# A change to a kernel

A Trainium2 kernel in raw Bass. Each change is traced through the code before it is run; then its result is given, and at the end why.

## The inputs

From the reference program:

~~~python
kernel_name = 'mk_flamingo_gated_d2_seqx_r4_7fe27d'
~~~

The reference program's inputs, by name, type and shape:

~~~text
x: float32 [32, 100, 256]
ctx_1024: float32 [32, 361, 256]
g_xattn: float32 [2]
g_ffn: float32 [2]
L0_xattn_Q_weight: float32 [256, 256]
L0_xattn_K_weight: float32 [256, 256]
L0_xattn_V_weight: float32 [256, 256]
L0_xattn_Q_A: float32 [16, 256]
L0_xattn_Q_B: float32 [256, 16]
L0_xattn_K_A: float32 [16, 256]
L0_xattn_K_B: float32 [256, 16]
L0_xattn_V_A: float32 [16, 256]
L0_xattn_V_B: float32 [256, 16]
L0_xattn_O_weight: float32 [256, 256]
L0_ffn_gate_w: float32 [8, 256]
L0_ffn_gate_b: float32 [8]
L0_ffn_w1: float32 [8, 1024, 256]
L0_ffn_b1: float32 [8, 1024]
L0_ffn_w2: float32 [8, 256, 1024]
L0_ffn_b2: float32 [8, 256]
L1_ffn_w1: float32 [1024, 256]
L1_ffn_b1: float32 [1024]
L1_ffn_w2: float32 [256, 1024]
L1_ffn_b2: float32 [256]
L1_ffn_gamma: float32 [256]
L1_ffn_beta: float32 [256]
~~~

## The kernel

This version passes the check below. Parts that the changes do not touch are left out, as marked.

~~~python
from contextlib import ExitStack
import concourse.bass as bass
from concourse import mybir
F32 = mybir.dt.float32
BF16 = mybir.dt.bfloat16
I32 = mybir.dt.int32
U32 = mybir.dt.uint32
ALU = mybir.AluOpType
ACT = mybir.ActivationFunctionType
AX = mybir.AxisListType.X
P = 128
B, S, D = 32, 100, 256
SK = 361
R = 16
E, HID = 8, 1024
KC = D // P
HC = HID // P
KEYS = [(0, 128), (128, 128), (256, SK - 256)]
TAIL = KEYS[2][1]
NTOK = B * S
SLOTS = 32
ROW = D + 1
QC = 4
QW = KC * HID // QC
U = 4
NG = B // U
CTX = KC * SK + 2 * D + D
EPS = 1e-5
MAGIC = 12582912.0
FLOOR = 1.0 / 256 - 0.5
def flamingo_kernel(nc, x, ctx_pack, ctx_tail, small, w_qk, w_vo, low, gateT, w1m, b1m, w2m, b2m, w1l, b1l, w2l, b2l, gamma, beta, out):
    rows_dram = nc.dram_tensor("token_rows", [NTOK, ROW], F32, kind="Internal").ap()
    y_dram = nc.dram_tensor("slot_outputs", [SLOTS * P, D], F32, kind="Internal").ap()
    rows_by_batch = rows_dram.rearrange("(b p) c -> p b c", p=S)
    with ExitStack() as stack:
        def sb(name, shape, dt=F32):
            return stack.enter_context(nc.sbuf_tensor(name, shape, dt))
        def sem(name):
            return stack.enter_context(nc.semaphore(name))
        def sems(name, n):
            return [sem(f"{name}{i}") for i in range(n)]
        X = sb("X", [P, B, D])
# ... lines 43 to 46 left out
        WK = sb("WK", [P, 4096])
# ... lines 48 to 60 left out
        MN = sb("MN", [P, 2 * KC * D])
# ... lines 62 to 77 left out
        tg = sb("tg", [P, 4])
# ... lines 79 to 81 left out
        pmagic = sb("pmagic", [P, 1])
# ... lines 83 to 86 left out
        st = sb("st", [P, 2, 6])
        mvA = sb("mvA", [P, U, 2])
        mvB = sb("mvB", [P, U, 2])
        veA = sb("veA", [P, U])
        veB = sb("veB", [P, U])
        rsA = sb("rsA", [P, U])
        rsB = sb("rsB", [P, U])
# ... lines 94 to 101 left out
        OH = sb("OH", [P, E, B], BF16)
# ... lines 103 to 113 left out
        nbA = sb("nbA", [P, U])
        amh = sb("amh", [P, U, 3])
        amx = sb("amx", [P, U, 3])
        inv1 = sb("inv1", [P, U])
# ... lines 118 to 129 left out
        EW = KC * HID
# ... lines 131 to 136 left out
        M, N = view(MN, 0, KC, D), view(MN, KC * D, KC, D)
# ... lines 138 to 140 left out
        le = view(WK, 3072 + 3 * E * B, SLOTS, E)
        xs = view(WK, 0, 2, ROW)
        xsw = view(WK, 516, D)
        xsT = view(WK, 772, KC, P)
        w1s = [view(WK, 1028, HID), view(MN, 0, HID)]
        hT = view(WK, 2052, HC, P)
        ysb = view(WK, 3076, 2, D)
        b1s = view(WK, 3588, 2, HC)
        ring3 = [W1A[:, r * CTX:(r + 1) * CTX] for r in range(U)]
        at = [0]
        def work3(*shape, dt=F32):
            n = 1
            for d in shape:
                n *= d
            v = view(W2A, at[0], *shape, dt=dt)
            at[0] += (n if dt == F32 else n // 2) + 7 & ~7
            return v
        yg = work3(2, D)
        xn3 = work3(D)
        xn3T = work3(KC, S)
        s1T = work3(3, S)
        h0 = work3(D)
        xq = work3(D)
        xqT = work3(KC, S, dt=BF16)
        hb = work3(HID)
        hg = work3(2, HID)
        hq = work3(HID)
        hqT = work3(HC, S, dt=BF16)
        osb = work3(2, D)
        gamma_bc = work3(D)
        beta_bc = work3(D)
        b1_bc = work3(HID)
        b2raw_bc = work3(D)
        gb2_bc = work3(D)
        PS = stack.enter_context(nc.psum_tensor("PS", [P, 8, 512], F32))
        def bank(i, n):
            return PS[:, i, 0:n]
        consts_set = sem("consts_set")
        pool_seq = sem("pool_seq")
        qk_in, vo_in, low_in, b2_in = sem("qk_in"), sem("vo_in"), sem("low_in"), sem("b2_in")
        small_in = sem("small_in")
        lraw_in = sem("lraw_in")
        x_in0, x_in1, x_in2 = sem("x_in0"), sem("x_in1"), sem("x_in2")
# ... lines 184 to 204 left out
        ctx3_in, bc_in, gb2_seq = sems("ctx3_in", U), sem("bc_in"), sem("gb2_seq")
        pos_set, yg_in = sem("pos_set"), sems("yg_in", 2)
        x2_ready, stat3_seq, mv3_ready, rstd3_ready, nb3_ready = sem("x2_ready"), sem("stat3_seq"), sem("mv3_ready"), sem("rstd3_ready"), sem("nb3_ready")
        xn3_ready, t31_done, xn3T_ready = sem("xn3_ready"), sem("t31_done"), sem("xn3T_ready")
        s1_done, s1T_ready, o1_done, x3_seq, mv4_ready, rstd4_ready, xb_ready = sem("s1_done"), sem("s1T_ready"), sem("o1_done"), sem("x3_seq"), sem("mv4_ready"), sem("rstd4_ready"), sem("xb_ready")
        pool_v3, pool_v4 = sem("pool_v3"), sem("pool_v4")
        inv1_ready, inv2_ready = sem("inv1_ready"), sem("inv2_ready")
        x_seq, h_seq = sem("x_seq"), sem("h_seq")
        xq_ready, tq_done, xqT_ready, f1_done, hb_ready, gelu_done = sem("xq_ready"), sem("tq_done"), sem("xqT_ready"), sem("f1_done"), sem("hb_ready"), sem("gelu_done")
# ... lines 214 to 217 left out
        def ge(eng, s, v):
            if not (isinstance(v, int) and v <= 0):
                eng.wait_ge(s, v)
        def ge_alone(eng, s, v):
            ge(eng, s, v)
            if not isinstance(v, int):
                eng.sem_inc(carrier[eng.engine], 1)
        def behind(g, j, lag, unroll, total):
            q, r = divmod(j - lag, unroll)
            g = g + q
            if isinstance(g, int) and not 0 <= g < total // unroll:
                return None
            return unroll * g + r, g, r
        def steps(eng, step, unroll, total, ends=1):
            for g in range(ends):
                for j in range(unroll):
                    step(g, j)
            with eng.Fori(ends, total // unroll) as g:
                for j in range(unroll):
                    step(g, j)
            for g in range(total // unroll, total // unroll + ends):
                for j in range(unroll):
                    step(g, j)
        block = stack.enter_context(nc.Block())
        @block.sync
        def _(sp):
            def load_x(b0, b1, s_in):
                sp.dma_start(X[0:S, b0:b1, :], x[b0:b1].rearrange("b p d -> p b d")).then_inc(s_in, 16)
# ... lines 246 to 248 left out
            def load_ctx(buf, s_in, b):
                sp.dma_start(buf[:, 0:CTX - D], ctx_pack[b]).then_inc(s_in, 16)
                sp.dma_start(buf[0:TAIL, CTX - D:CTX], ctx_tail[b]).then_inc(s_in, 16)
            def step(g, j):
# ... lines 253 to 267 left out
                if it := behind(g, j, 8, U, B):
                    if it[2] == U - 1:
                        store_weights(it[1])
            def store_weights(bg):
                ge(sp, route_done, bg + 1)
                sp.dma_start(rows_by_batch[:, bass.ds(U * bg, U), D:ROW], w_tab[0:S, bass.ds(U * bg, U)].unsqueeze(2),
                             allow_slow_non_contiguous=True).then_inc(w_stored, 16)
            for g in range(2):
                for j in range(U):
# ... lines 277 to 295 left out
            def store_y(g, j):
                if it := behind(g, j, 1, 2, SLOTS):
                    s, _, r = it
                    ge(sp, y_ready, s + 1)
                    sp.dma_start(y_dram[bass.ds(s * P, P), :], ysb[:, r, :]).then_inc(y_stored[r], 16)
            steps(sp, store_y, 2, SLOTS)
            sp.wait_ge(h1_done, SLOTS)
            def step3(g, j):
                if it := behind(g, j, 0, U, B):
                    b, _, r = it
                    ge(sp, o1_done, b - U + 1)
                    load_ctx(ring3[r], ctx3_in[r], b)
                if it := behind(g, j, 7, U, B):
                    b, _, r = it
                    ge(sp, out_ready, b + 1)
                    sp.dma_start(out[b], osb[0:S, r % 2, :]).then_inc(out_stored[r % 2], 16)
                if isinstance(g, int) and (g, j) == (0, U - 1):
                    sp.wait_ge(y_done, SLOTS)
                    for v, src in ((gamma_bc, gamma), (beta_bc, beta), (b1_bc, b1l), (b2raw_bc, b2l)):
                        sp.dma_start(v, src.partition_broadcast(P)).then_inc(bc_in, 16)
            steps(sp, step3, U, B, ends=2)
            for s in out_stored:
# ... lines 318 to 324 left out
        def _(pool):
            gp = nc.gpsimd
            gp.memset(ident[:, :], 0.0).then_inc(pool_seq, 1)
            gp.memset(tri[:, :], 1.0).then_inc(pool_seq, 1)
            gp.memset(nhalf[:, :], -0.5).then_inc(consts_set, 1)
            gp.memset(eps_t[:, :], EPS).then_inc(consts_set, 1)
            pool.wait_ge(pool_seq, 2)
            gp.affine_select(out=ident[:, :], in_=ident[:, :], compare_op=ALU.not_equal, fill=1.0, base=0,
                             pattern=[[-1, P]], channel_multiplier=1).then_inc(consts_set, 1)
            gp.affine_select(out=tri[:, :], in_=tri[:, :], compare_op=ALU.is_gt, fill=0.0, base=0,
                             pattern=[[1, P]], channel_multiplier=-1).then_inc(consts_set, 1)
            gp.memset(ones_b[:, :], 1.0).then_inc(consts_set, 1)
            gp.memset(ones_f[:, :], 1.0).then_inc(consts_set, 1)
            gp.memset(nmagic[:, :], -MAGIC).then_inc(consts_set, 1)
            gp.memset(pmagic[:, :], MAGIC).then_inc(consts_set, 1)
            gp.memset(zeros[:, :], 0.0).then_inc(consts_set, 1)
            gp.iota(iota_row[:, :], [[1, P]], base=0, channel_multiplier=0,
                    allow_small_or_imprecise_dtypes=True).then_inc(consts_set, 1)
            gp.iota(iota_b[:, :], [[1, P]], base=0, channel_multiplier=0,
                    allow_small_or_imprecise_dtypes=True).then_inc(consts_set, 1)
            gp.iota(batch_no[:, :, :], [[1, B], [0, SLOTS]], base=0, channel_multiplier=0,
                    allow_small_or_imprecise_dtypes=True).then_inc(consts_set, 1)
            gp.iota(part_no[:, :], [[0, 1]], base=0, channel_multiplier=1,
                    allow_small_or_imprecise_dtypes=True).then_inc(consts_set, 1)
            gp.iota(rev[:, :], [[-1, E]], base=E, channel_multiplier=0,
                    allow_small_or_imprecise_dtypes=True).then_inc(consts_set, 1)
            pool.wait_ge(consts_set, CONSTS)
            def rstd(b, r, mv_ready, mv, ve, rs, ve_done, ready):
                ge(pool, mv_ready, b + 1)
                gp.tensor_tensor(ve[0:S, r:r + 1], mv[0:S, r, 1:2], eps_t[0:S, :], ALU.add).then_inc(ve_done, 1)
                ge(pool, ve_done, b + 1)
                gp.tensor_tensor(rs[0:S, r:r + 1], ve[0:S, r:r + 1], nhalf[0:S, :], ALU.pow).then_inc(ready, 1)
            def step1(g, j):
                if it := behind(g, j, 0, U, B):
                    rstd(it[0], it[2], mv1_ready, mvA, veA, rsA, pool_v1, rstd1_ready)
                if it := behind(g, j, 3, U, B):
                    rstd(it[0], it[2], mv2_ready, mvB, veB, rsB, pool_v2, rstd2_ready)
            steps(pool, step1, U, B)
            pool.wait_ge(tok_ready, 1)
            for s in xn2_stored:
                pool.wait_ge(s, 16 * B // 2)
            pool.wait_ge(w_stored, 16 * NG)
            def gather_rows(g, j):
                if it := behind(g, j, 0, 2, SLOTS):
                    s, _, r = it
                    ge(pool, xsw_ready, s - 1)
                    gp.tensor_copy(idx_c[:, r:r + 1], tok_u[:, bass.ds(s, 1)]).then_inc(idx_set, 1)
                    ge_alone(pool, idx_set, s + 1)
                    gp.indirect_dma_start(xs[:, r, :], None, rows_dram,
                                          bass.IndirectOffsetOnAxis(idx_c[:, r:r + 1], 0)).then_inc(xs_in[r], 16)
            steps(pool, gather_rows, 2, SLOTS)
            for s in y_stored:
                pool.wait_ge(s, 16 * SLOTS // 2)
            def step3(g, j):
                if it := behind(g, j, 0, U, B):
                    b, _, r = it
                    ge(pool, x2_ready, b - 1)
                    gp.tensor_copy(idx_c[0:S, r % 2:r % 2 + 1], pos_u[0:S, bass.ds(b, 1)]).then_inc(pos_set, 1)
                    ge_alone(pool, pos_set, b + 1)
                    gp.indirect_dma_start(yg[0:S, r % 2, :], None, y_dram,
                                          bass.IndirectOffsetOnAxis(idx_c[0:S, r % 2:r % 2 + 1], 0)).then_inc(yg_in[r % 2], 16)
                if it := behind(g, j, 4, U, B):
                    b, _, r = it
                    ge_alone(pool, x_seq, 5 * b + 4)
                    gp.tensor_scalar(inv1[0:S, r:r + 1], amx[0:S, r, 1:2], wdq[0:S, 0:1], 1.0, ALU.mult, ALU.mult).then_inc(inv1_ready, 1)
                if it := behind(g, j, 1, U, B):
                    b, bg, r = it
                    ge_alone(pool, yg_in[r % 2], 16 * (2 * bg + r // 2 + 1))
                    gp.tensor_tensor(X[0:S, b, :], X[0:S, b, :], yg[0:S, r % 2, :], ALU.add).then_inc(x2_ready, 1)
                if it := behind(g, j, 3, U, B):
                    b, _, r = it
                    ge_alone(pool, mv4_ready, b + 1)
                    gp.tensor_scalar(veB[0:S, r:r + 1], mvB[0:S, r, 1:2], 1.0 + EPS, EPS * EPS, ALU.mult, ALU.add).then_inc(pool_v4, 1)
                    ge(pool, pool_v4, b + 1)
                    gp.tensor_tensor(rsB[0:S, r:r + 1], veB[0:S, r:r + 1], nhalf[0:S, :], ALU.pow).then_inc(rstd4_ready, 1)
                    if isinstance(b, int) and b == 0:
                        pool.wait_ge(gb2_seq, 1)
                    ge_alone(pool, x_seq, 5 * b + 1)
                    gp.tensor_tensor(X[0:S, b, :], X[0:S, b, :], gb2_bc[0:S, :], ALU.add).then_inc(xb_ready, 1)
                if it := behind(g, j, 1, U, B):
                    b, _, r = it
                    rstd(b, r, mv3_ready, mvA, veA, rsA, pool_v3, rstd3_ready)
                    ge_alone(pool, rstd3_ready, b + 1)
                    gp.tensor_scalar(nbA[0:S, r:r + 1], rsA[0:S, r:r + 1], mvA[0:S, r, 0:1], -1.0, ALU.mult, ALU.mult).then_inc(nb3_ready, 1)
                if it := behind(g, j, 6, U, B):
                    b, _, r = it
                    ge_alone(pool, h_seq, 3 * b + 2)
                    gp.tensor_scalar(inv2[0:S, r:r + 1], amh[0:S, r, 1:2], wdq[0:S, 1:2], 1.0, ALU.mult, ALU.mult).then_inc(inv2_ready, 1)
            steps(pool, step3, U, B, ends=2)
        @block.tensor
        def _(pe):
            mm = nc.tensor.matmul
            pe.wait_ge(low_in, 16)
            for i in range(3):
                for f in range(KC):
                    last = mm(PS[:, i, f * D:(f + 1) * D], low_sb[:, i, 1, f * P:(f + 1) * P], low_sb[:, i, 0, :],
                              start=(f == 0), stop=(f == KC - 1), skip_group_check=True)
                last.then_inc(low_done, 1)
            def weight_product(i, a, b):
                pe.wait_ge(eff_done, 2 + i)
                for c in range(KC):
                    for f in range(KC):
                        last = mm(bank(4 + 2 * i + c, D), a[:, f, c * P:(c + 1) * P], b[:, f, :], start=(f == 0), stop=(f == KC - 1))
                last.then_inc(prod_done, 1)
            weight_product(0, eff_q, eff_k)
            pe.wait_ge(consts_set, CONSTS)
            def transposes(b_, src, n_rows, n):
                for c in range(n):
                    last = nc.tensor.transpose(PS[:, b_, c * n_rows:(c + 1) * n_rows],
                                               src[0:n_rows, c * P:(c + 1) * P], ident[0:n_rows, 0:n_rows])
                return last
            def step1(g, j):
# ... lines 437 to 496 left out
                if isinstance(g, int) and (g, j) == (1, 1):
                    pe.wait_ge(wsum_ready, 2 * QC)
                    pe.wait_ge(logit_done, 2)
                    mm(PS[:, 7, 64:64 + 2 * QC], ones_f[:, :], wstat[:, :], start=True, stop=True).then_inc(wsum_done, 1)
            for g in range(2):
                for j in range(U):
# ... lines 503 to 510 left out
            oh = OH[0:S, :, :].rearrange("p e b -> p (e b)")
            mm(PS[:, 1, 0:E * B], ones_b[0:S, :], oh, start=True, stop=True).then_inc(count_done, 1)
            mm(PS[0:S, 0, 0:E * B], tri[0:S, 0:S], oh, start=True, stop=True).then_inc(count_done, 1)
            for b in range(B):
                if b % 8 == 0:
# ... lines 516 to 545 left out
            def step3(g, j):
                if it := behind(g, j, 2, U, B):
                    b, _, r = it
                    ge(pe, xn3_ready, b + 1)
                    transposes(0, xn3, S, KC).then_inc(t31_done, 1)
                if it := behind(g, j, 4, U, B):
                    b, _, r = it
                    ge(pe, xq_ready, b + 1)
                    ge(pe, x3_seq, min(2 * b + 3, 2 * B) if isinstance(b, int) else 2 * b + 3)
                    transposes(2, xq, S, KC).then_inc(tq_done, 1)
                if it := behind(g, j, 2, U, B):
                    b, bg, r = it
                    ge(pe, xn3T_ready, b + 1)
                    ge(pe, ctx3_in[r], 32 * (bg + 1))
                    for k, (k0, kn) in enumerate(KEYS):
                        for c in range(KC):
                            last = mm(PS[0:kn, 1, k * S:(k + 1) * S], ring3[r][:, c * SK + k0:c * SK + k0 + kn], xn3T[:, c, :],
                                      start=(c == 0), stop=(c == KC - 1))
                    last.then_inc(s1_done, 1)
                if it := behind(g, j, 7, U, B):
                    b, _, r = it
                    ge(pe, hqT_ready, b + 1)
                    ge(pe, out_ready, b)
                    for c in range(HC):
                        last = mm(PS[0:S, 3, 0:D], hqT[:, c, :], w2q[:, c, :], start=(c == 0), stop=(c == HC - 1))
                    last.then_inc(f2_done, 1)
                if it := behind(g, j, 2, U, B):
                    b, _, r = it
                    ge(pe, s1T_ready, b + 1)
                    ge(pe, x3_seq, 2 * b - 1)
                    for k, (k0, kn) in enumerate(KEYS):
                        last = mm(PS[0:S, 2, 0:D], s1T[0:kn, k, :], ring3[r][0:kn, KC * SK + k * D:KC * SK + (k + 1) * D],
                                  start=(k == 0), stop=(k == 2))
                    last.then_inc(o1_done, 1)
                if it := behind(g, j, 4, U, B):
                    b, _, r = it
                    ge(pe, xqT_ready, b + 1)
                    ge(pe, hb_ready, b)
                    for half in range(2):
                        for k in range(KC):
                            last = mm(PS[0:S, 4 + half, :], xqT[:, k, :], w1q[:, k, half * 512:(half + 1) * 512],
                                      start=(k == 0), stop=(k == KC - 1))
                    last.then_inc(f1_done, 1)
                if it := behind(g, j, 6, U, B):
                    b, _, r = it
                    ge(pe, hq_ready, b + 1)
                    for c in range(HC):
                        last = nc.tensor.transpose(PS[:, 6 + c // 4, c % 4 * S:(c % 4 + 1) * S], hq[0:S, c * P:(c + 1) * P], ident[0:S, 0:S])
                    last.then_inc(th_done, 1)
            steps(pe, step3, U, B, ends=2)
        @block.scalar
        def _(act):
            def copy(dst, src, **kw):
                return nc.scalar.activation(dst, src, ACT.Copy, **kw)
            def flat(ap):
                return ap.rearrange("p a b -> p (a b)")
            def weight_chunk(g, j, i):
# ... lines 603 to 618 left out
            act.wait_ge(small_in, 16 * 2)
            nc.scalar.activation(tg[:, :], small_bc[:, 0:4], ACT.Tanh).then_inc(tanh_done, 1)
            def product_out(i, dst, scale):
                act.wait_ge(prod_done, i + 1)
                for c in range(KC):
                    copy(dst[:, c, :], bank(4 + 2 * i + c, D), scale=scale).then_inc(mn_ready, 1)
            product_out(0, M, D ** -0.5)
            def step1(g, j):
                if it := behind(g, j, 3, U, B):
                    ge(act, tt_done, it[0] + 1)
                    copy(flat(tT[:, :, :]), bank(4, KC * S)).then_inc(tt_ready, 1)
                weight_chunk(g, j, 0)
                if it := behind(g, j, 1, U, B):
                    ge(act, q_done, it[0] + 1)
                    copy(flat(qT[:, :, :]), bank(1, KC * S)).then_inc(q_ready, 1)
                if it := behind(g, j, 2, U, B):
                    ge(act, t2_done, it[0] + 1)
# ... lines 636 to 638 left out
                if it := behind(g, j, 4, U, B):
                    ge(act, t3_done, it[0] + 1)
                    copy(flat(xn2T[:, :, :]), bank(6, KC * S)).then_inc(xn2T_ready, 1)
                if it := behind(g, j, 8, U, B + U):
                    if it[2] == 0:
                        ge(act, route_seq, LINKS * it[1] + 2)
                        nc.scalar.activation(rt[0:S, 1, :], rt[0:S, 0, :], ACT.Exp).then_inc(rexp_done, 1)
                if it := behind(g, j, 0, U, B):
                    ge(act, t1_done, it[0] + 1)
                    copy(flat(xnT[:, :, :]), bank(0, KC * S)).then_inc(xnT_ready, 1)
                weight_chunk(g, j, 2)
                if it := behind(g, j, 1, U, B):
# ... lines 651 to 666 left out
            def step2(g, j):
                if it := behind(g, j, 1, 2, SLOTS):
                    s, _, r = it
                    ge(act, b1_ready, s + 1)
                    ge(act, h0_done, s + 1)
                    for c in range(HC // 2):
                        last = nc.scalar.activation(hT[:, c, :], PS[:, 0, c * P:(c + 1) * P], ACT.Relu, bias=b1s[:, r, c:c + 1])
                    last.then_inc(hT0_ready, 1)
                if it := behind(g, j, 0, 2, SLOTS):
                    ge(act, x_done, it[0] + 1)
                    copy(flat(xsT[:, :, :]), bank(5, D)).then_inc(xsT_ready, 1)
            steps(act, step2, 2, SLOTS)
            def step3(g, j):
                if it := behind(g, j, 2, U, B):
                    b, _, r = it
                    ge(act, t31_done, b)
                    ge_alone(act, nb3_ready, b + 1)
                    nc.scalar.activation(xn3[0:S, :], X[0:S, b, :], ACT.Identity, bias=nbA[0:S, r:r + 1],
                                         scale=rsA[0:S, r:r + 1]).then_inc(xn3_ready, 1)
                if it := behind(g, j, 4, U, B):
                    b, _, r = it
                    ge(act, x_seq, 5 * b + 5)
                    nc.scalar.activation(xq[0:S, :], h0[0:S, :], ACT.Identity, bias=pmagic[0:S, :],
                                         scale=amx[0:S, r, 2:3]).then_inc(xq_ready, 1)
                if it := behind(g, j, 2, U, B):
                    ge(act, t31_done, it[0] + 1)
                    copy(flat(xn3T[:, :, :]), bank(0, KC * S)).then_inc(xn3T_ready, 1)
                if it := behind(g, j, 7, U, B):
                    b, _, r = it
                    ge(act, th_done, b + 1)
                    nc.scalar.activation(hqT[:, :, :].rearrange("p (u c) b -> p u (c b)", u=2), PS[:, 6:8, 0:4 * S],
                                         ACT.Identity, bias=nmagic[:, :]).then_inc(hqT_ready, 1)
                if it := behind(g, j, 4, U, B):
                    b, _, r = it
                    ge(act, tq_done, b + 1)
                    nc.scalar.activation(flat(xqT[:, :, :]), bank(2, KC * S),
                                         ACT.Identity, bias=nmagic[:, :]).then_inc(xqT_ready, 1)
                if it := behind(g, j, 2, U, B):
                    ge(act, s1_done, it[0] + 1)
                    copy(flat(s1T[:, 0:2, :]), bank(1, 2 * S), scale=1.0 / S)
                    copy(s1T[0:TAIL, 2, :], PS[0:TAIL, 1, 2 * S:3 * S], scale=1.0 / S).then_inc(s1T_ready, 1)
                if it := behind(g, j, 5, U, B):
                    b, _, r = it
                    ge(act, hb_ready, b + 1)
                    nc.scalar.activation(hg[0:S, r % 2, :], hb[0:S, :], ACT.Gelu).then_inc(gelu_done, 1)
                if it := behind(g, j, 6, U, B):
                    b, _, r = it
                    ge(act, h_seq, 3 * b + 3)
                    nc.scalar.activation(hq[0:S, :], hg[0:S, r % 2, :], ACT.Identity, bias=pmagic[0:S, :],
                                         scale=amh[0:S, r, 2:3]).then_inc(hq_ready, 1)
            steps(act, step3, U, B, ends=2)
        @block.vector
        def _(dve):
            v = nc.vector
            def link(ins, s, value):
                ins.then_inc(s, 1)
                dve.wait_ge(s, value)
            def flat(ap):
                return ap.rearrange("p a b -> p (a b)")
            dve.wait_ge(qk_in, 16)
            for i, (raw, eff) in enumerate(((raw_q, eff_q), (raw_k, eff_k), (raw_v, eff_v))):
                if i == 2:
                    dve.wait_ge(vo_in, 16)
                dve.wait_ge(low_done, i + 1)
                v.tensor_tensor(flat(eff[:, :, :]), PS[:, i, :], flat(raw[:, :, :]), ALU.add).then_inc(eff_done, 1)
            def norm(dst, b, r, mv, rs):
                return v.tensor_scalar(dst, X[0:S, b, :], mv[0:S, r, 0:1], rs[0:S, r:r + 1], ALU.subtract, ALU.mult)
            def bc(ap, n_):
                return ap.unsqueeze(2).broadcast_to([ap.shape[0], ap.shape[1], n_])
            def route(g, piece):
# ... lines 737 to 742 left out
                L = logit[0:S, :, :]
                T = [rt[0:S, i, :].rearrange("p (b e) -> p b e", b=U) for i in range(6)]
                V = [rv[0:S, i, :] for i in range(10)]
# ... lines 746 to 792 left out
                else:
                    v.tensor_reduce(w_tab[0:S, bass.ds(U * g, U)], T[4], AX, ALU.add).then_inc(route_done, 1)
            def weights_slot(j, i):
                pair = ((raw_w1, flat(w1q[:, :, :])), (raw_w2, flat(w2q[:, :, :])))
                if (j, i) == (2, 0):
                    dve.wait_ge(wsum_done, 1)
                    v.tensor_reduce(wmean[:, :], PS[:, 7, 64:64 + 2 * QC].rearrange("p (w c) -> p w c", w=2), AX, ALU.add).then_inc(dve_w, 1)
                if (j, i) == (2, 1):
                    dve.wait_ge(dve_w, 1)
                    v.tensor_scalar(wmean[:, :], wmean[:, :], 1.0 / (HID * D), EPS, ALU.mult, ALU.max).then_inc(dve_w, 1)
                if (j, i) == (2, 2):
                    dve.wait_ge(dve_w, 2)
                    v.reciprocal(wscale[:, :], wmean[:, :]).then_inc(dve_w, 1)
                    v.tensor_copy(wdq[:, 0:1], wmean[:, 0:1])
                    dve.wait_ge(tanh_done, 1)
                    v.tensor_tensor(wdq[:, 1:2], wmean[:, 1:2], tg[:, 3:4], ALU.mult).then_inc(dve_w, 1)
                n = {(2, 3): (0,), (2, 4): (1,), (2, 5): (2,), (3, 0): (3,), (3, 2): (4,), (3, 3): (5,), (3, 4): (6,), (3, 5): (7,)}.get((j, i), ())
                for c in n:
                    raw, q = pair[c // QC]
                    cols = slice(c % QC * QW, (c % QC + 1) * QW)
                    dve.wait_ge(wround_done, c + 1)
                    v.tensor_scalar(q[:, cols], raw[:, cols], MAGIC, 1.0, ALU.subtract, ALU.min).then_inc(dve_w, 1)
                if (j, i) in ((3, 1), (3, 5)):
                    w = i // 5
                    dve.wait_ge(dve_w, 4 + QC * (w + 1))
                    v.tensor_scalar(pair[w][1], pair[w][1], -1.0, None, ALU.max).then_inc(quant_done, 1)
            def route_slot(g, j, i):
                if isinstance(g, int) and g == 1:
                    weights_slot(j, i)
                if it := behind(g, j, 8, U, B + U):
                    bg, slot = it[1], 6 * it[2] + i
                    if not isinstance(bg, int) or bg < NG - 1:
                        if slot != 2:
                            route(bg, slot - (slot > 2))
                    elif slot == 0:
                        for piece in range(LINKS + 1):
                            route(bg, piece)
            dve.wait_ge(x_in0, 16)
            def step1(g, j):
                if it := behind(g, j, 0, U, B):
                    b, _, r = it
                    v.bn_stats(st[0:S, 0, :], X[0:S, b, :]).then_inc(stat1_seq, 1)
                route_slot(g, j, 0)
                if it := behind(g, j, 2, U, B):
                    b, _, r = it
                    ge(dve, exp_done, b + 1)
                    v.reciprocal(rsum_inv[0:S, r:r + 1], rowsum[0:S, r:r + 1]).then_inc(coef_seq, 1)
                if it := behind(g, j, 0, U, B):
                    b, _, r = it
                    ge_alone(dve, stat1_seq, b + 1)
                    v.bn_aggr(mvA[0:S, r, :], st[0:S, 0, :]).then_inc(mv1_ready, 1)
                route_slot(g, j, 1)
                if it := behind(g, j, 2, U, B):
# ... lines 846 to 848 left out
                    ge(dve, coef_seq, 2 * b + 1)
                    v.tensor_tensor(coef[0:S, r:r + 1], rsum_inv[0:S, r:r + 1], tg[0:S, 0:1], ALU.mult).then_inc(coef_seq, 1)
                route_slot(g, j, 2)
                if it := behind(g, j, 0, U, B):
                    b, _, r = it
                    ge(dve, t1_done, b)
                    ge(dve, rstd1_ready, b + 1)
                    norm(xn[0:S, :], b, r, mvA, rsA).then_inc(xn_ready, 1)
                if it := behind(g, j, 3, U, B):
                    b, _, r = it
                    ge(dve, coef_seq, 2 * (b + 1))
                    ge(dve, o_done, b + 1)
                    v.scalar_tensor_tensor(X[0:S, b, :], PS[0:S, 5, 0:D], coef[0:S, r:r + 1], X[0:S, b, :],
                                           ALU.mult, ALU.add).then_inc(res_done, 1)
                route_slot(g, j, 3)
                if it := behind(g, j, 3, U, B):
                    b, _, r = it
                    ge_alone(dve, res_done, b + 1)
                    v.bn_stats(st[0:S, 1, :], X[0:S, b, :]).then_inc(stat2_seq, 1)
                if it := behind(g, j, 3, U, B):
                    b, _, r = it
                    ge_alone(dve, stat2_seq, b + 1)
                    v.bn_aggr(mvB[0:S, r, :], st[0:S, 1, :]).then_inc(mv2_ready, 1)
                route_slot(g, j, 4)
                if it := behind(g, j, 1, U, B):
                    b, _, r = it
                    ge(dve, s_done, b + 1)
                    v.tensor_reduce(negmax[0:S, r:r + 1], PS[0:S, 2, 0:SK], AX, ALU.max, negate=True).then_inc(max_done, 1)
                if it := behind(g, j, 3, U, B):
                    b, bg, r = it
                    ge(dve, t3_done, b - 1)
                    ge(dve, xn2_stored[r % 2], 16 * (2 * bg + r // 2))
                    ge(dve, rstd2_ready, b + 1)
                    norm(xn2[0:S, r % 2, 0:D], b, r, mvB, rsB).then_inc(xn2_ready, 1)
                if it := behind(g, j, 4, U, B):
                    b, bg, r = it
                    if isinstance(b, int) and b == 0:
                        dve.wait_ge(consts_set, CONSTS)
                    ge(dve, l_done, b + 1)
                    v.tensor_tensor(logit[0:S, r, :], PS[0:S, 7, 0:E], small_bc[0:S, 4:4 + E], ALU.add).then_inc(logit_done, 1)
                route_slot(g, j, 5)
            for j in range(U):
# ... lines 891 to 902 left out
            def then(ins):
                nonlocal n
                n += 1
                link(ins, plan_seq, n)
            EB = E * B
# ... lines 908 to 934 left out
            def place_chunk(c):
                v.tensor_tensor(place[0:S, 8 * c:8 * c + 8, :], bc(r_b[0:S, 8 * c:8 * c + 8], P),
                                iota_b[0:S, :].unsqueeze(1).broadcast_to([S, 8, P]), ALU.is_equal).then_inc(place_ready, 1)
# ... lines 938 to 941 left out
            dve.wait_ge(plan_seq, n)
            v.tensor_reduce(ex_f[0:1, 0, :], le[0:1, :, :], AX, ALU.add).then_inc(plan_seq, 1)
            place_chunk(1)
            n += 1
            dve.wait_ge(plan_seq, n)
            v.tensor_scalar(expert_of[0:1, :], ex_f[0:1, 0, :], E - 1.0, None, ALU.min).then_inc(slots_ready, 1)
            place_chunk(2)
            place_chunk(3)
            v.tensor_copy(pos_u[0:S, :], pos[0:S, :])
            dve.wait_ge(inv_done, 1)
            then(v.tensor_copy(id_b[:, :], PS[:, 2, SLOTS:2 * SLOTS]))
            v.scalar_tensor_tensor(tok_u[:, :], id_b[:, :], float(S), PS[:, 2, 0:SLOTS], ALU.mult, ALU.add).then_inc(tok_ready, 1)
            dve.wait_ge(b2_in, 16)
            v.tensor_scalar(flat(b2_bc[:, :, :]), flat(b2_bc[:, :, :]), tg[:, 2:3], None, ALU.mult).then_inc(b2_scaled, 1)
            dve.wait_ge(slots_ready, 1)
            dve.wait_ge(b2_scaled, 1)
            dve.wait_ge(w_in, 16 * W_DMAS)
            def step2(g, j):
                now, before = behind(g, j, 0, 2, SLOTS), behind(g, j, 1, 2, SLOTS)
                if now:
                    s, sg, r = now
                    ge(dve, x_done, s)
                    ge(dve, xs_in[r], 16 * (sg + 1))
                    v.tensor_scalar(xsw, xs[:, r, 0:D], xs[:, r, D:ROW], None, ALU.mult).then_inc(xsw_ready, 1)
                    e = dve.value_load(expert_of[0:1, bass.ds(s, 1)], min_val=0, max_val=E - 1)
                    v.tensor_copy(b1s[:, r, :], b1_tab[:, e, :]).then_inc(b1_ready, 1)
# ... lines 968 to 971 left out
                if before:
                    s, _, r = before
                    ge(dve, b1_ready, s + 1)
                    ge(dve, h1_done, s + 1)
                    for c in range(HC // 2, HC):
                        last = v.tensor_scalar(hT[:, c, :], PS[:, 1, (c - 4) * P:(c - 3) * P], b1s[:, r, c:c + 1], 0.0, ALU.add, ALU.max)
                    last.then_inc(hT1_ready, 1)
                if now:
                    for k in range(KC):
                        last = v.tensor_copy(w1s[k][:, HID // 2:], W1[:, e, k, HID // 2:])
                    last.then_inc(w1_ready, 1)
                if before:
                    s, sg, r = before
                    e = dve.value_load(expert_of[0:1, bass.ds(s, 1)], min_val=0, max_val=E - 1)
                    ge(dve, y_stored[r], 16 * sg)
                    ge(dve, y_done, s + 1)
                    v.scalar_tensor_tensor(ysb[:, r, :], PS[:, 4, 0:D], tg[:, 2:3], b2_bc[:, e, :], ALU.mult, ALU.add).then_inc(y_ready, 1)
            steps(dve, step2, 2, SLOTS, ends=2)
            def step3(g, j):
                H = lambda r, i: amh[0:S, r, i:i + 1]
                Q = lambda r, i: amx[0:S, r, i:i + 1]
                n3 = behind(g, j, 1, U, B)
                q = behind(g, j, 3, U, B)
                h = behind(g, j, 6, U, B)
                if q:
                    b, _, r = q
                    ge_alone(dve, x3_seq, 2 * b + 1)
                    v.bn_stats(st[0:S, 1, :], X[0:S, b, :]).then_inc(x3_seq, 1)
                if h:
                    b, _, r = h
                    ge(dve, h_seq, 3 * b + 1)
                    v.tensor_scalar(H(r, 1), H(r, 0), EPS, 1.0 / 127, ALU.max, ALU.mult).then_inc(h_seq, 1)
                if q:
                    b, _, r = q
                    ge_alone(dve, x3_seq, 2 * b + 2)
                    v.bn_aggr(mvB[0:S, r, :], st[0:S, 1, :]).then_inc(mv4_ready, 1)
                if h:
                    b, _, r = h
                    ge(dve, h_seq, 3 * b + 2)
                    v.reciprocal(H(r, 2), H(r, 1)).then_inc(h_seq, 1)
                if q:
                    b, _, r = q
                    if isinstance(b, int) and b == 0:
                        dve.wait_ge(bc_in, 16 * 4)
                        v.tensor_scalar(gb2_bc, b2raw_bc, tg[:, 3:4], None, ALU.mult).then_inc(gb2_seq, 1)
                    ge(dve, xq_ready, b)
                    ge(dve, mv4_ready, b + 1)
                    v.scalar_tensor_tensor(h0[0:S, :], X[0:S, b, :], mvB[0:S, r, 0:1], gamma_bc[0:S, :],
                                           ALU.subtract, ALU.mult).then_inc(x_seq, 1)
                if n3:
                    b, _, r = n3
                    ge_alone(dve, x2_ready, b + 1)
                    v.bn_stats(st[0:S, 0, :], X[0:S, b, :]).then_inc(stat3_seq, 1)
                if it := behind(g, j, 5, U, B):
                    b, _, r = it
                    ge(dve, inv1_ready, b + 1)
                    ge(dve, gelu_done, b)
                    ge(dve, f1_done, b + 1)
                    v.scalar_tensor_tensor(hb[0:S, :], flat(PS[0:S, 4:6, :]), inv1[0:S, r:r + 1],
                                           b1_bc[0:S, :], ALU.mult, ALU.add).then_inc(hb_ready, 1)
                if n3:
                    b, _, r = n3
                    ge_alone(dve, stat3_seq, b + 1)
                    v.bn_aggr(mvA[0:S, r, :], st[0:S, 0, :]).then_inc(mv3_ready, 1)
                if q:
                    b, _, r = q
                    ge(dve, rstd4_ready, b + 1)
                    ge(dve, x_seq, 5 * b + 1)
                    v.scalar_tensor_tensor(h0[0:S, :], h0[0:S, :], rsB[0:S, r:r + 1], beta_bc[0:S, :],
                                           ALU.mult, ALU.add).then_inc(x_seq, 1)
                    ge(dve, x_seq, 5 * b + 2)
                    v.tensor_reduce(Q(r, 0), h0[0:S, :], AX, ALU.max, apply_absolute_value=True).then_inc(x_seq, 1)
                if it := behind(g, j, 2, U, B):
                    b, _, r = it
                    ge(dve, o1_done, b + 1)
                    v.scalar_tensor_tensor(X[0:S, b, :], PS[0:S, 2, 0:D], tg[0:S, 1:2], X[0:S, b, :], ALU.mult, ALU.add).then_inc(x3_seq, 1)
                if q:
                    b, _, r = q
                    ge(dve, x_seq, 5 * b + 3)
                    v.tensor_scalar(Q(r, 1), Q(r, 0), EPS, 1.0 / 127, ALU.max, ALU.mult).then_inc(x_seq, 1)
                if it := behind(g, j, 7, U, B):
                    b, bg, r = it
                    ge(dve, inv2_ready, b + 1)
                    ge(dve, out_stored[r % 2], 16 * (2 * bg + r // 2))
                    ge(dve, xb_ready, b + 1)
                    ge(dve, f2_done, b + 1)
                    v.scalar_tensor_tensor(osb[0:S, r % 2, :], PS[0:S, 3, 0:D], inv2[0:S, r:r + 1], X[0:S, b, :],
                                           ALU.mult, ALU.add).then_inc(out_ready, 1)
                if q:
                    b, _, r = q
                    ge(dve, x_seq, 5 * b + 4)
                    v.reciprocal(Q(r, 2), Q(r, 1)).then_inc(x_seq, 1)
                if it := behind(g, j, 5, U, B):
                    b, _, r = it
                    ge(dve, gelu_done, b + 1)
                    v.tensor_reduce(H(r, 0), hg[0:S, r % 2, :], AX, ALU.max, apply_absolute_value=True).then_inc(h_seq, 1)
            steps(dve, step3, U, B, ends=3)
LINKS = 22
CONSTS = 14
W_DMAS = 1 + NG + (NG - 2) + 1
_OUTS = [((B, S, D), "float32")]
def kernel(**inputs):
    import numpy as np
    import concourse.bacc as bacc
    from concourse.bass_utils import run_bass_kernel_spmd
    a = {k: np.asarray(v) for k, v in inputs.items()}
    def chunked(w):
        return w.reshape(w.shape[0] // P, P, w.shape[1]).transpose(1, 0, 2)
    def side_by_side(*ws):
        return np.concatenate([w.reshape(P, -1) for w in ws], axis=1)
    ctx = a["ctx_1024"]
    ctxT = ctx.transpose(0, 2, 1).reshape(B, KC, P, SK).transpose(0, 2, 1, 3).reshape(B, P, KC * SK)
    rows = ctx[:, 0:2 * P].reshape(B, 2, P, D).transpose(0, 2, 1, 3).reshape(B, P, 2 * D)
    arrays = [
        ("x", a["x"]),
        ("ctx_pack", np.concatenate([ctxT, rows], axis=2)),
        ("ctx_tail", ctx[:, 2 * P:]),
        ("small", np.concatenate([a["g_xattn"], a["g_ffn"], a["L0_ffn_gate_b"]])),
# ... lines 1090 to 1104 left out
    for name, arr in arrays:
        arr = np.ascontiguousarray(arr)
        feeds[f"in_{name}"] = arr
        args.append(nc.dram_tensor(f"in_{name}", arr.shape, mybir.dt.from_np(arr.dtype), kind="ExternalInput").ap())
    for i, (shape, dtype) in enumerate(_OUTS):
        args.append(nc.dram_tensor(f"out_{i}", shape, mybir.dt.from_np(np.dtype(dtype)), kind="ExternalOutput").ap())
# ... lines 1111 to 1114 left out
~~~

## The check

Each version is built for the chip and then run in the instruction-level simulator with its race detector on. The run must end, and the outputs must be finite and agree with the reference within bounds. A version can fail by a data race, a semaphore race, a deadlock, NaN or inf, wrong values, a read of memory that it has not written, or a refusal by the build. The simulator fills memory that was never written with NaN and refuses most reads of bytes that still belong to an earlier tile.

## Change 1, to the kernel above

~~~diff
--- before.py
+++ after.py
@@ -159,7 +159,7 @@
         xn3 = work3(D)
         xn3T = work3(KC, S)
         s1T = work3(3, S)
-        h0 = work3(D)
+        h0 = work3(2, D)
         xq = work3(D)
         xqT = work3(KC, S, dt=BF16)
         hb = work3(HID)
@@ -686,7 +686,7 @@
                 if it := behind(g, j, 4, U, B):
                     b, _, r = it
                     ge(act, x_seq, 5 * b + 5)
-                    nc.scalar.activation(xq[0:S, :], h0[0:S, :], ACT.Identity, bias=pmagic[0:S, :],
+                    nc.scalar.activation(xq[0:S, :], h0[0:S, r % 2, :], ACT.Identity, bias=pmagic[0:S, :],
                                          scale=amx[0:S, r, 2:3]).then_inc(xq_ready, 1)
                 if it := behind(g, j, 2, U, B):
                     ge(act, t31_done, it[0] + 1)
@@ -991,64 +991,65 @@
                 H = lambda r, i: amh[0:S, r, i:i + 1]
                 Q = lambda r, i: amx[0:S, r, i:i + 1]
                 n3 = behind(g, j, 1, U, B)
-                q = behind(g, j, 3, U, B)
+                ll = behind(g, j, 3, U, B)
+                q = behind(g, j, 4, U, B)
                 h = behind(g, j, 6, U, B)
+                if ll:
+                    b, _, r = ll
+                    ge(dve, o1_done, b + 1)
+                    v.scalar_tensor_tensor(X[0:S, b, :], PS[0:S, 2, 0:D], tg[0:S, 1:2], X[0:S, b, :], ALU.mult, ALU.add).then_inc(x3_seq, 1)
                 if q:
                     b, _, r = q
+                    ge(dve, x_seq, 5 * b + 2)
+                    v.tensor_reduce(Q(r, 0), h0[0:S, r % 2, :], AX, ALU.max, apply_absolute_value=True).then_inc(x_seq, 1)
+                if n3:
+                    b, _, r = n3
+                    ge_alone(dve, x2_ready, b + 1)
+                    v.bn_stats(st[0:S, 0, :], X[0:S, b, :]).then_inc(stat3_seq, 1)
+                if ll:
+                    b, _, r = ll
                     ge_alone(dve, x3_seq, 2 * b + 1)
                     v.bn_stats(st[0:S, 1, :], X[0:S, b, :]).then_inc(x3_seq, 1)
+                if q:
+                    b, _, r = q
+                    ge(dve, x_seq, 5 * b + 3)
+                    v.tensor_scalar(Q(r, 1), Q(r, 0), EPS, 1.0 / 127, ALU.max, ALU.mult).then_inc(x_seq, 1)
                 if h:
                     b, _, r = h
                     ge(dve, h_seq, 3 * b + 1)
                     v.tensor_scalar(H(r, 1), H(r, 0), EPS, 1.0 / 127, ALU.max, ALU.mult).then_inc(h_seq, 1)
-                if q:
-                    b, _, r = q
-                    ge_alone(dve, x3_seq, 2 * b + 2)
-                    v.bn_aggr(mvB[0:S, r, :], st[0:S, 1, :]).then_inc(mv4_ready, 1)
-                if h:
-                    b, _, r = h
-                    ge(dve, h_seq, 3 * b + 2)
-                    v.reciprocal(H(r, 2), H(r, 1)).then_inc(h_seq, 1)
-                if q:
-                    b, _, r = q
-                    if isinstance(b, int) and b == 0:
-                        dve.wait_ge(bc_in, 16 * 4)
-                        v.tensor_scalar(gb2_bc, b2raw_bc, tg[:, 3:4], None, ALU.mult).then_inc(gb2_seq, 1)
-                    ge(dve, xq_ready, b)
-                    ge(dve, mv4_ready, b + 1)
-                    v.scalar_tensor_tensor(h0[0:S, :], X[0:S, b, :], mvB[0:S, r, 0:1], gamma_bc[0:S, :],
-                                           ALU.subtract, ALU.mult).then_inc(x_seq, 1)
-                if n3:
-                    b, _, r = n3
-                    ge_alone(dve, x2_ready, b + 1)
-                    v.bn_stats(st[0:S, 0, :], X[0:S, b, :]).then_inc(stat3_seq, 1)
-                if it := behind(g, j, 5, U, B):
-                    b, _, r = it
-                    ge(dve, inv1_ready, b + 1)
-                    ge(dve, gelu_done, b)
-                    ge(dve, f1_done, b + 1)
-                    v.scalar_tensor_tensor(hb[0:S, :], flat(PS[0:S, 4:6, :]), inv1[0:S, r:r + 1],
-                                           b1_bc[0:S, :], ALU.mult, ALU.add).then_inc(hb_ready, 1)
                 if n3:
                     b, _, r = n3
                     ge_alone(dve, stat3_seq, b + 1)
                     v.bn_aggr(mvA[0:S, r, :], st[0:S, 0, :]).then_inc(mv3_ready, 1)
                 if q:
                     b, _, r = q
-                    ge(dve, rstd4_ready, b + 1)
-                    ge(dve, x_seq, 5 * b + 1)
-                    v.scalar_tensor_tensor(h0[0:S, :], h0[0:S, :], rsB[0:S, r:r + 1], beta_bc[0:S, :],
-                                           ALU.mult, ALU.add).then_inc(x_seq, 1)
-                    ge(dve, x_seq, 5 * b + 2)
-                    v.tensor_reduce(Q(r, 0), h0[0:S, :], AX, ALU.max, apply_absolute_value=True).then_inc(x_seq, 1)
-                if it := behind(g, j, 2, U, B):
-                    b, _, r = it
-                    ge(dve, o1_done, b + 1)
-                    v.scalar_tensor_tensor(X[0:S, b, :], PS[0:S, 2, 0:D], tg[0:S, 1:2], X[0:S, b, :], ALU.mult, ALU.add).then_inc(x3_seq, 1)
-                if q:
-                    b, _, r = q
-                    ge(dve, x_seq, 5 * b + 3)
-                    v.tensor_scalar(Q(r, 1), Q(r, 0), EPS, 1.0 / 127, ALU.max, ALU.mult).then_inc(x_seq, 1)
+                    ge(dve, x_seq, 5 * b + 4)
+                    v.reciprocal(Q(r, 2), Q(r, 1)).then_inc(x_seq, 1)
+                if h:
+                    b, _, r = h
+                    ge(dve, h_seq, 3 * b + 2)
+                    v.reciprocal(H(r, 2), H(r, 1)).then_inc(h_seq, 1)
+                if ll:
+                    b, _, r = ll
+                    ge_alone(dve, x3_seq, 2 * b + 2)
+                    v.bn_aggr(mvB[0:S, r, :], st[0:S, 1, :]).then_inc(mv4_ready, 1)
+                if it := behind(g, j, 5, U, B):
+                    b, _, r = it
+                    ge(dve, inv1_ready, b + 1)
+                    ge(dve, gelu_done, b)
+                    ge(dve, f1_done, b + 1)
+                    v.scalar_tensor_tensor(hb[0:S, :], flat(PS[0:S, 4:6, :]), inv1[0:S, r:r + 1],
+                                           b1_bc[0:S, :], ALU.mult, ALU.add).then_inc(hb_ready, 1)
+                if ll:
+                    b, _, r = ll
+                    if isinstance(b, int) and b == 0:
+                        dve.wait_ge(bc_in, 16 * 4)
+                        v.tensor_scalar(gb2_bc, b2raw_bc, tg[:, 3:4], None, ALU.mult).then_inc(gb2_seq, 1)
+                    ge(dve, xq_ready, b - 1)
+                    ge(dve, mv4_ready, b + 1)
+                    v.scalar_tensor_tensor(h0[0:S, r % 2, :], X[0:S, b, :], mvB[0:S, r, 0:1], gamma_bc[0:S, :],
+                                           ALU.subtract, ALU.mult).then_inc(x_seq, 1)
                 if it := behind(g, j, 7, U, B):
                     b, bg, r = it
                     ge(dve, inv2_ready, b + 1)
@@ -1057,14 +1058,16 @@
                     ge(dve, f2_done, b + 1)
                     v.scalar_tensor_tensor(osb[0:S, r % 2, :], PS[0:S, 3, 0:D], inv2[0:S, r:r + 1], X[0:S, b, :],
                                            ALU.mult, ALU.add).then_inc(out_ready, 1)
-                if q:
-                    b, _, r = q
-                    ge(dve, x_seq, 5 * b + 4)
-                    v.reciprocal(Q(r, 2), Q(r, 1)).then_inc(x_seq, 1)
                 if it := behind(g, j, 5, U, B):
                     b, _, r = it
                     ge(dve, gelu_done, b + 1)
                     v.tensor_reduce(H(r, 0), hg[0:S, r % 2, :], AX, ALU.max, apply_absolute_value=True).then_inc(h_seq, 1)
+                if ll:
+                    b, _, r = ll
+                    ge(dve, rstd4_ready, b + 1)
+                    ge(dve, x_seq, 5 * b + 1)
+                    v.scalar_tensor_tensor(h0[0:S, r % 2, :], h0[0:S, r % 2, :], rsB[0:S, r:r + 1], beta_bc[0:S, :],
+                                           ALU.mult, ALU.add).then_inc(x_seq, 1)
             steps(dve, step3, U, B, ends=3)
 LINKS = 22
 CONSTS = 14
~~~

### Trace

1. Hunks in order.
   - Allocation: `h0 = work3(D)` becomes `work3(2, D)` in the `W2A` view; later offsets move by 256 words.
   - Scalar step3: the `xq` activation reads `h0[0:S, r % 2, :]`.
   - Vector step3: `q` moves from lag 3 to lag 4, and `ll` is new at lag 3. The x3 residual update moves from lag 2 to lag 3, at the head of the step.
   - `ll` now holds the residual, `bn_stats`, `bn_aggr`, the `gb2` multiply, the first `h0` write and the second `h0` write.
   - `q` now holds the `Q(r, 0)` reduce, the `Q(r, 1)` scale and the `Q(r, 2)` reciprocal.
   - `ge(dve, xq_ready, b)` becomes `b - 1`. Among the semaphores touched: `x3_seq`, `x_seq`, `mv4_ready`, `xq_ready`, `gb2_seq`.

2. Space. `at[0] += (n ...) + 7 & ~7` parses as `(n + 7) & ~7`. Growth is 256 words, 1 KiB per partition. Sum in fp32 words: yg 512, xn3 256, xn3T 200, s1T 300→304, h0 512, xq 256, xqT 200/2=100→104, hb 1024, hg 2048, hq 1024, hqT 800/2=400, osb 512, gamma 256, beta 256, b1 1024, b2raw 256, gb2 256. Running: 512, 768, 968, 1272, 1784, 2040, 2144, 3168, 5216, 6240, 6640, 7152, 7408, 7664, 8688, 8944, 9200. The size of `W2A` is in the lines left out. The step-2 weights for 8 experts with HC*D = 2048 values each would be 16384 in number if all were held; even half that in fp32 words is 8192. The capacity cannot be formed from printed lines, and the sum rises from 8944 to 9200 words; no printed line shows an overflow.

3. `x3_seq` order. Per batch two increments: residual, then stats. Does the order of increments still match the values waited on? New loop at trip t: residual of b = t-3 gives 2b+1, then `bn_stats` waits `2 * b + 1` and gives 2b+2. For b=0: 1, 2; b=1: 3, 4. In the old code the residual for b=t-2 came after stats for t-3: residual 0 → 1 at t=2; t=3 stats 0 → 2, residual 1 → 3. The sequence of values is the same: residual b is the (2b+1)th, stats b the (2b+2)th.

4. PE waits on `x3_seq`. The o1 matmul for b at lag 2 waits `2 * b - 1`, meaning residual b-1 done (bank 2 read). The `xq` transpose for b at lag 4 waits `min(2 * b + 3, 2 * B)`, residual b+1 done, before writing bank 2.
   PE at trip t, in order: xn3 transpose t-2, xq transpose t-4, s1 t-2, f2 t-7, o1 t-2, f1 t-4, th t-6. Before xq transpose t-4, o1 of t-3 was issued (trip t-1), and 2(t-4)+3 = 2(t-3)+1 means residual t-3 done. The new DVE issues residual t-3 at the head of trip t.
   Then o1 of t-2 waits 2(t-2)-1 = 2(t-3)+1: already met. Bank 2 is protected against the Scalar read of the xq transpose by what? o1 of t-2 follows `s1T_ready` t-1; Scalar's trip t order is xn3, xq, xn3T, hqT, xqT (bank 2 read), s1T. So s1T t-2 comes after xqT t-4 on Scalar; ScalarE is strict FIFO and the ordering was the same before, untouched here.

5. Cycle search, trip t in DVE: residual t-3 needs o1 t-3, from PE's trip t-1. That needs s1T t-3 and x3_seq for residual t-4, done. Next `reduce` t-4 needs x_seq 5(t-4)+2, the previous trip's tail. `bn_stats` n3 t-1 needs x2 t-1 from Pool.
   Pool trip t in order: gather t (waits `x2_ready` t-1, i.e. batches up to t-2 done), inv1 for t-4 waits `x_seq` 5(t-4)+4, x2 add t-1, then rstd4 t-3 and xb t-3, rstd3 t-1, inv2 t-6.
   So inv1 t-4 sits before x2 add t-1 on Pool, and needs the `Q(r, 1)` scale of t-4, the fourth `x_seq` increment.

6. Where is that fourth increment on DVE now? Old: in trip t-1 (lag 3), before trip t. New: q at lag 4, so the scale of t-4 is issued in trip t. In DVE's trip t the order is: residual t-3, reduce t-4, then n3's `ge_alone(dve, x2_ready, b + 1)` with b = t-1, then stats t-3, then scale t-4. Does the n3 wait sit ahead of the scale that Pool needs?
   Take t=4: DVE waits `x2_ready` ≥ 4 (b=3). Pool at t=4: gather 4, then inv1 with b=0 waits `x_seq` ≥ 4, and only afterwards does the x2 add for b=3.

7. Count `x_seq` for batch 0. Which increments exist before that DVE wait? First `h0` write → 1 and second → 2 at t=3 (ll, b=0). The reduce at t=4 → 3, since `ge(dve, x_seq, 2)` is met. The scale → 4 stands after n3's wait. So `x_seq` stays at 3 while DVE waits `x2_ready` ≥ 4.

8. Could `x2_ready` already be 4? Pool increments it only in the lag-1 block, once per trip: t=1 → 1, t=2 → 2, t=3 → 3, t=4 → 4. The t=4 increment is behind `ge_alone(pool, x_seq, 5 * b + 4)`, which for b=0 is `x_seq` ≥ 4. `ge_alone` calls `ge` and so waits; its `sem_inc` is only on a carrier. In Pool's printed order the inv1 block with lag 4 precedes the lag-1 add. Thus Pool waits for 4 with 3 available, and DVE waits for 4 with 3 available.

9. Is trip t=4 reached, and is it really the same trip? U=4, `steps(..., ends=2)` for Pool: g=0 has j 0..3, g=1 j=0 is t=4. `behind(1, 0, 4, 4, 32)`: divmod(-4, 4) = (-1, 0), g=0, b=0. `behind(1, 0, 1, 4, 32)`: divmod(-1, 4) = (-1, 3), g=0, b=3. DVE at (1, 0): n3 gives b=3 likewise, q gives b=0, ll divmod(-3,4) = (-1,1), b=1. Both sides are confirmed.
   Does anything stop earlier? At t=3 on DVE: residual 0 needs o1 0; n3 b=2 needs x2 of 3, from Pool's t=3 add, no inv1 then. `mv4_ready` → 1, h0 first write, then `rstd4_ready` ≥ 1 from Pool's t=3 lag-3 block, which needs `mv4_ready` 1, then `gb2_seq` and `x_seq` ≥ 1, each already produced. The Pool lag-1 block then needs `mv3_ready` 3, given by n3's aggr at t=3. It proceeds.
   The SP load of the bc constants waits only `y_done` in (0, 3), after `o1_done` ≥ 0, so it is not blocked.

10. Remaining places. `h0` slots: b writes slot b%2 after `xq_ready` ≥ b-1, i.e. xq of b-2 done, the last reader of that slot; DVE's reduce of b-2 is two trips back. This closes. `xb` t-3 on Pool writes `X` after `x_seq` 5b+1, but the increment numbers must still be in batch order: batch b ends with reciprocal 5b+5 at trip b+4 before ll's first write of b+1 in the same trip, so 5(b+1)+1 follows. Consistent.

11. Weighing. The circular wait in steps 6 to 9 does not depend on timing: Vector at trip 4 holds the batch-0 scale behind `x2_ready` ≥ 4, and Pool holds the fourth `x2_ready` behind that scale's `x_seq` ≥ 4. No other engine increments either semaphore in the printed lines. The unseen size of `W2A` is the only earlier possible failure, and nothing printed supports it. The forecast is a hang in phase 3.

Verdict before the run: it deadlocks (chance of passing: 3 in 100).

### Result

The version deadlocked.

~~~text
DeadlockException: Deadlock detected!
simulate(): machine quiescent with 26 timeline(s) still parked — deadlock:
  core 0 I-2008: parked on SemWait { wait: SyncWait { sync_type: semaphore, id: 213, ant_name: Some("xq_ready"), wait_mode: sem_ge_imm, wait_value: Some(1), wait_reg: None }, receive_overhead_ns: 12 }
  core 0 I-2893: parked on SemWait { wait: SyncWait { sync_type: semaphore, id: 211, ant_name: Some("x_seq"), wait_mode: sem_ge_imm, wait_value: Some(5), wait_reg: None }, receive_overhead_ns: 8 }
  core 0 I-298: parked on SemWait { wait: SyncWait { sync_type: semaphore, id: 202, ant_name: Some("o1_done"), wait_mode: sem_ge_imm, wait_value: Some(3), wait_reg: None }, receive_overhead_ns: 0 }
  core 0 I-4398: parked on SemWait { wait: SyncWait { sync_type: semaphore, id: 192, ant_name: Some("x2_ready"), wait_mode: sem_ge_imm, wait_value: Some(4), wait_reg: None }, receive_overhead_ns: 7 }
[cut]
~~~

## Trying a fix

Steps 6 to 8 found this: x2_ready at 4 is Vector's batch-3 statistics wait; Pool's inv1 waits x_seq at 4 ahead of that addition. Scalar's x_seq at 5, PE's xq_ready at 1 and sync's o1_done at 3 follow. The message is cut. Moving Pool's addition first breaks the ring.

~~~diff
--- before.py
+++ after.py
@@ -384,12 +384,12 @@
                     gp.indirect_dma_start(yg[0:S, r % 2, :], None, y_dram,
                                           bass.IndirectOffsetOnAxis(idx_c[0:S, r % 2:r % 2 + 1], 0)).then_inc(yg_in[r % 2], 16)
-                if it := behind(g, j, 4, U, B):
-                    b, _, r = it
-                    ge_alone(pool, x_seq, 5 * b + 4)
-                    gp.tensor_scalar(inv1[0:S, r:r + 1], amx[0:S, r, 1:2], wdq[0:S, 0:1], 1.0, ALU.mult, ALU.mult).then_inc(inv1_ready, 1)
                 if it := behind(g, j, 1, U, B):
                     b, bg, r = it
                     ge_alone(pool, yg_in[r % 2], 16 * (2 * bg + r // 2 + 1))
                     gp.tensor_tensor(X[0:S, b, :], X[0:S, b, :], yg[0:S, r % 2, :], ALU.add).then_inc(x2_ready, 1)
+                if it := behind(g, j, 4, U, B):
+                    b, _, r = it
+                    ge_alone(pool, x_seq, 5 * b + 4)
+                    gp.tensor_scalar(inv1[0:S, r:r + 1], amx[0:S, r, 1:2], wdq[0:S, 0:1], 1.0, ALU.mult, ALU.mult).then_inc(inv1_ready, 1)
                 if it := behind(g, j, 3, U, B):
                     b, _, r = it
~~~

At trip 4 Pool adds batch 3 before waiting for the batch-0 scale, so Vector reaches that scale. The remaining waits then resolve across all engines in each trip; counts and space do not change. The main risk is a race hidden by the hang: the first h0 write of the next batch increments x_seq behind the reciprocal in Vector's order. The passing kernel's h_seq uses the same order, so a pass is likely. Chance of passing: 86 in 100.

The patched version passed the check.

The run confirms that the one reordering lets the version end with correct outputs and no race reported; a chip was not tried. It cures the fault and keeps all of the change. It gives up a little freedom: `inv1` of a batch now stands behind the gather wait `yg_in` of a later batch. Vector's n3 `bn_stats` could instead have moved behind the `Q(r, 1)` scale. That place was not tested.

## Why change 1 failed

The rule comes from the code: each stream runs its waits in order, so two streams hang when each holds the other's missing increment behind its own wait. Pool's order also stood in the passing kernel. There lag 3 issued the scale one trip before the n3 wait that now precedes it. A chip would hang too (not run); the Trainium skill's page on debugging hangs names unsatisfiable semaphore waits as a cause.

The trace in hindsight. The forecast of a hang was right. Steps 6 to 8 decided it, and step 9 confirmed the batch numbers of trip 4 on both engines.

Step 10 has false words: "DVE's reduce of b-2 is two trips back". The reduce of b-2 runs in trip b+2 and the first `h0` write of b in trip b+3, so it is one trip back. The slot is still safe, since `xq_ready` ≥ b-1 covers Scalar's read, which itself follows that reduce.

Step 2 rested on left-out lines for the size of `W2A` and closed nothing. The build accepted the version, and the patched version passed with the same allocation. It passed with no second fault showing behind the hang.

To carry over. When a software-pipelined stage is moved to a later trip, compare each semaphore increment it makes with its consumer's place in the other engine's step. Check that the moved increment does not stand behind a wait whose producer comes after that consumer in the other engine's order, be it in the same trip or a later one.
